# A change to a kernel

A Trainium2 kernel in raw Bass for eight cores. Each change is traced through the code before it is run; then its result is given, and at the end why.

## The inputs

The reference program's inputs, by name, type and shape, before any split over the cores:

~~~text
L0_attn_x: float32 [8, 512, 128]
L0_attn_w_q: float32 [128, 64]
L0_attn_w_k: float32 [128, 64]
L0_attn_w_v1: float32 [128, 64]
L0_attn_w_v2: float32 [64, 128]
L0_ffn_w_gate: int32 [384, 128]
L0_ffn_w_up: int32 [384, 128]
L0_ffn_w_down: int32 [128, 384]
L1_attn_gamma: float32 [128]
L1_attn_beta: float32 [128]
L1_attn_Wq: float32 [128, 1024]
L1_attn_Wv: float32 [128, 1024]
L1_attn_Wr: float32 [128, 1024]
L1_attn_u_bias: float32 [8, 128]
L1_attn_v_bias: float32 [8, 128]
L1_attn_Wout: float32 [1024, 128]
L1_attn_bout: float32 [128]
L1_ffn_w_gate: float32 [352, 128]
L1_ffn_w_up: float32 [352, 128]
L1_ffn_w_down: float32 [128, 352]
L2_attn_w_attn: float32 [128, 384]
L2_attn_w_proj: float32 [128, 128]
L2_attn_embk: float32 [128, 8]
L2_attn_embv: float32 [128, 8]
L2_ffn_w_gate: float32 [352, 128]
L2_ffn_w_up: float32 [352, 128]
L2_ffn_w_down: float32 [128, 352]
L3_attn_Wq_down: float32 [128, 1024]
L3_attn_Wk_down: float32 [128, 1024]
L3_attn_Wv_down: float32 [128, 1024]
L3_attn_Wq_up_c: float32 [64, 4]
L3_attn_Wq_up_e: float32 [64, 4]
L3_attn_Wk_up_c: float32 [64, 4]
L3_attn_Wk_up_e: float32 [64, 4]
L3_attn_Wv_up: float32 [64, 8]
L3_attn_Wc: float32 [128, 128]
L3_ffn_router_w: float32 [128, 8]
L3_ffn_router_b: float32 [8]
L3_ffn_expert_up: float32 [8, 512, 128]
L3_ffn_expert_down: float32 [8, 128, 512]
~~~

## The kernel

This version passes the check below. Parts that the changes do not touch are left out, as marked.

~~~python
from contextlib import ExitStack
import numpy as np
import concourse.bass as bass
from concourse import mybir
F32 = mybir.dt.float32
BF16 = mybir.dt.bfloat16
I32 = mybir.dt.int32
ALU = mybir.AluOpType
ACT = mybir.ActivationFunctionType
AX = mybir.AxisListType
P = 128
D = 128
B, S = 8, 512
NT = S // P
# ... lines 15 to 19 left out
E, FF = 8, 512
FC = FF // P
class Event:
    def __init__(self, scope, name, step=1):
        self.sem, self.step = scope.sem(name), step
    def at(self, n):
        return self.sem, n * self.step
class Slots:
    def __init__(self, scope, name, per):
        self.sem, self.per = scope.sem(name), per
    def at(self, i, n):
        return self.sem, i * self.per + n
# ... lines 32 to 38 left out
class Scope:
    def __init__(self, nc, stack, prefix):
        self.nc, self.stack, self.prefix = nc, stack, prefix
# ... lines 42 to 46 left out
    def sb(self, name, shape, dt=F32):
        return self.stack.enter_context(self.nc.sbuf_tensor(self.prefix + name, shape, dt))
    def ps(self, name, shape, dt=F32):
        return self.stack.enter_context(self.nc.psum_tensor(self.prefix + name, shape, dt))
# ... lines 51 to 53 left out
    def ev(self, name):
        return Event(self, name)
# ... lines 56 to 93 left out
        self.peak, self.scale, self.rscale = [m.sb("q_" + s, [P, n // 16]) for s in ("peak", "scale", "rscale")]
WARMING = 4
HN, HD = 16, 8
ITEMS = HN * NT
# ... lines 98 to 113 left out
def send_terms(eng, dram, parts, made, side, sem):
    whole = dram[:, :]
# ... lines 116 to 127 left out
def layers_0_and_1(nc, w, x_in, kept, x_out):
    H, F = 8, 128
# ... lines 130 to 140 left out
    with ExitStack() as stack:
# ... lines 142 to 158 left out
        low, total, inv = m.sb("low", [P, 2, NT]), m.sb("total", [P, 2, NT]), m.sb("inv", [P, NT])
        prob, probT = m.sb("prob", [P, 3, S]), m.sb("probT", [P, 2, S])
        g_th, g = m.sb("g_th", [P, S]), m.sb("g", [P, 2, S])
# ... lines 162 to 175 left out
        zeros = m.sb("zeros", [P, kept.W])
# ... lines 177 to 187 left out
        pY, pF, pG, pU = [m.ps(n, [P, S]) for n in ("pY", "pF", "pG", "pU")]
        pS, pP = m.ps("pS", [P, 2, S]), m.ps("pP", [P, 2, S])
        x_read = [m.sem(f"x_read{s}") for s in range(B)]
        first_loaded, loaded, pool_set = [m.sem(n) for n in ("first_loaded", "loaded", "pool_set")]
# ... lines 192 to 198 left out
        scored, low_made, exp_made = per("scored", NT), per("low_made", NT), per("exp_made", NT)
        probT_ready, probT_kept, attended = per("probT_ready", NT), per("probT_kept", NT), per("attended", NT)
# ... lines 201 to 255 left out
        with nc.Block() as block:
# ... lines 257 to 351 left out
            def _(dve):
# ... lines 353 to 393 left out
                def attention_out(i):
                    dve.wait_ge(*exp_made.at(i, NT))
                    if i:
                        dve.wait_ge(*s_made.at(i - 1, 1))
                    dve.reciprocal(inv[:, :], total[:, i % 2, :]).then_inc(inv_made.sem, 1)
                    dve.wait_ge(*inv_made.at(i, 1))
                    dve.wait_ge(*attended.at(i, NT))
                    if i:
                        dve.wait_ge(*gated.at(i - 1, 1))
                    dve.tensor_tensor(tokens(s_out[:, :]), tokens(pY[:, :]), inv[:, :].unsqueeze(2).to_broadcast([P, NT, D]), ALU.mult).then_inc(s_made.sem, 1)
# ... lines 404 to 410 left out
                def gate_out(i):
                    dve.wait_ge(*ffn_tanh.at(i, 1))
                    if i >= 2:
                        dve.wait_ge(*gated.at(i - 2, 1))
                    dve.scalar_tensor_tensor(g[:, i % 2, :], g_th[:, :], 1.0, pF[:, :], ALU.add, ALU.mult).then_inc(g_made.sem, 1)
# ... lines 416 to 571 left out
                def inverse(k):
                    dve.wait_ge(*exp1_made.at(k + 1))
                    if k >= 2:
                        dve.wait_ge(*normed.at(k - 1))
                    dve.reciprocal(inv1[:, k % 2, :], total1[:, k % 2, :]).then_inc(inv1_made.sem, 1)
# ... lines 577 to 603 left out
            def _(act):
# ... lines 605 to 620 left out
                def gate(i, c):
                    act.wait_ge(*gate_ready.at(i, c + 1))
                    act.activation(th[:, c % 2, :], pG[:, :], ACT.Tanh).then_inc(gate_tanh.sem, 1)
# ... lines 624 to 730 left out
                def exps1(k):
# ... lines 732 to 736 left out
                    for b in range(GROUP):
                        cut = slice(b * P, (b + 1) * P)
# ... lines 739 to 765 left out
                def keep_mix(k):
                    act.wait_ge(*mixed.at(k + 1))
                    act.activation(mixT[:, :, k * GT:(k + 1) * GT].rearrange("p h t -> p t h"), mix_bank(k).rearrange("p (t h) -> p t h", h=H),
                                   ACT.Identity, bias=betaT[:, :], scale=gammaT[:, :]).then_inc(mix_kept.sem, 1)
# ... lines 770 to 786 left out
                for c in range(HC4):
                    act.wait_ge(*hid1T_ready.at(c + 1))
                    rows_of = min(P, HID4 - c * P)
                    act.copy(hid1T[0:rows_of, c, :], (pG[:, :], pU[:, :], pT)[c][0:rows_of, :]).then_inc(hid1T_kept.sem, 1)
                act.wait_ge(*ffn1_ready.at(1))
                act.activation(g_th[:, :], pF[:, :], ACT.Tanh).then_inc(ffn1_tanh.sem, 1)
            @block.tensor
            def _(pe):
                def scores(i, t):
                    if t >= 2:
                        pe.wait_ge(*exp_made.at(i, t - 1))
                    elif i:
                        pe.wait_ge(*exp_made.at(i - 1, t + 3))
                    n = (t + 1) * P
                    pe.matmul(pS[:, t % 2, 0:n], qT[:, i % 2, t * P:n], xnT[:, i % 2, 0:n], start=True, stop=True)
                    pe.matmul(pS[:, t % 2, t * P:n], identb[:, :], maskb[:, :], start=False, stop=True,
                              skip_group_check=True).then_inc(scored.sem, 1)
                def turn(i, t):
                    pe.wait_ge(*exp_made.at(i, t + 1))
# ... lines 806 to 834 left out
                def attend(i, t):
                    pe.wait_ge(*probT_kept.at(i, t + 1))
                    if t == 0 and i:
                        pe.wait_ge(*s_made.at(i - 1, 1))
                    for u in range(t + 1):
                        last = pe.matmul(pY[:, t * P:(t + 1) * P], probT[:, t % 2, u * P:(u + 1) * P], v[:, i % 2, u, :],
                                         start=(u == 0), stop=(u == t))
                    last.then_inc(attended.sem, 1)
                def gate(i, c):
                    if i == 0 and c == 0:
                        pe.wait_ge(*ffn_made.at(1))
                    if c:
                        pe.wait_ge(*gate_made.at(i, c))
                    else:
                        pe.wait_ge(*q_kept.at(i, 1))
                    pe.matmul(pG[:, :], wg[:, c * P:(c + 1) * P], xnT[:, i % 2, :], start=True, stop=True).then_inc(gate_ready.sem, 1)
# ... lines 851 to 856 left out
                def down(i, t):
                    pe.wait_ge(*h_made.at(i, HC))
                    if t == 0 and i:
                        pe.wait_ge(*g_made.at(i - 1, 1))
                    for c in range(HC):
                        last = pe.matmul(pF[:, t * P:(t + 1) * P], hT[i % 2][:, c, t * P:(t + 1) * P], wd[:, c * D:(c + 1) * D],
                                         start=(c == 0), stop=(c == HC - 1))
                    if t == NT - 1:
                        last.then_inc(ffn_ready.sem, 1)
# ... lines 866 to 912 left out
                def turn_own():
                    pe.wait_ge(*xq_made.at(1))
                    pe.wait_ge(*exp_made.at(B - 1, NT))
# ... lines 916 to 931 left out
                pe.matmul(pY[:, D:2 * D], wqT[:, :], wkT[:, :], start=True, stop=True).then_inc(products_ready.sem, 1)
# ... lines 933 to 1013 left out
                pe.wait_ge(*exp_made.at(B - 1, NT))
# ... lines 1015 to 1124 left out
def layer2(nc, w, kept, x_in, x_out):
    SB, TB = 3, 3
# ... lines 1127 to 1129 left out
    W = kept.W
    straight = kept.straight
    SLOTS = kept.SLOTS
    STEP = S + P
    with ExitStack() as stack:
# ... lines 1135 to 1142 left out
        vz = m.sb("vz", [P, NT, HN, P // 2])
# ... lines 1144 to 1149 left out
        wc = m.sb("wc", [P, D])
# ... lines 1151 to 1157 left out
        nothing = m.sb("nothing", [P, 1])
        low, total, inv, invT = m.sb("low", [P, ITEMS]), m.sb("total", [P, P]), m.sb("inv", [P, P]), m.sb("invT", [P, P])
        prob, probT = m.sb("prob", [P, 3, (NT - 1) * STEP + W]), m.sb("probT", [P, 3, S])
# ... lines 1161 to 1163 left out
        inv_rows, yT = qf, kf
# ... lines 1165 to 1167 left out
        g_th, g_a = [z[:, :].rearrange("p (t d) -> p t d", t=NT) for z in (rest_q, rest_k)]
        pS, pT = m.ps("pS", [P, SB, S]), m.ps("pT", [P, TB, S])
        pY, pA = m.ps("pY", [P, S]), m.ps("pA", [P, S])
        gate_bank = lambda t: (pS[:, 0, :], pS[:, 1, :], pS[:, 2, :], pA[:, :])[t]
        up_bank = lambda t: (pT[:, 1, :], pY[:, :], pT[:, 0, :], pT[:, 2, :])[t]
        out_bank = lambda n: pS[:, (2, 0)[n], :]
# ... lines 1174 to 1176 left out
        def skewed(dram, h):
            whole = straight(dram, h)
            return bass.AP(whole.tensor, whole.offset + 1, [[W + 1, P], [P * W, NT], [1, R]])
        loaded, first_loaded, pool_set, dve_set = [m.sem(n) for n in ("loaded", "first_loaded", "pool_set", "dve_set")]
# ... lines 1181 to 1197 left out
        vz_cleared, v_kept = m.ev("vz_cleared"), m.ev("v_kept")
# ... lines 1199 to 1201 left out
        ffn_ready, g_tanh = m.ev("ffn_ready"), m.ev("g_tanh")
        places_ready, places_kept = m.ev("places_ready"), m.ev("places_kept")
        scored, low_made, exp_made = m.ev("scored"), m.ev("low_made"), m.ev("exp_made")
        far_made = m.ev("far_made")
        probT_ready, attended = m.ev("probT_ready"), m.ev("attended")
# ... lines 1207 to 1209 left out
        inv_spread, yT_made, s_ready = m.ev("inv_spread"), m.ev("yT_made"), m.ev("s_ready")
        chain = m.ev("chain")
        HH = HN // 2
# ... lines 1213 to 1231 left out
        bank_of = {one: r % TB for r, one in enumerate(turns)}
# ... lines 1233 to 1241 left out
        weights = [(last_k[:, :], w["L2_last_k"]), (place_k[:, :], w["L2_place_k"]), (place_last[:, :], w["L2_place_last"]),
                   (place_v[:, :], w["L2_place_v"]), (every_last_v[:, :], w["L2_last_v"][0, 0:HD].partition_broadcast(R)),
# ... lines 1244 to 1250 stand in the diff
                for dst, src in first_weights:
                    sp.dma_start(dst, src).then_inc(first_loaded, 16)
                for dst, src in weights:
                    sp.dma_start(dst, src).then_inc(loaded, 16)
                for side in (qs, ks):
                    sp.dma_start(side[KR6:, :, :].rearrange("p h t -> p (h t)"), w["no_terms"][0, :].partition_broadcast(P - KR6)).then_inc(rows_cleared.sem, 16)
# ... lines 1257 to 1266 left out
                def send_band(k):
                    if k >= SLOTS:
                        sp.wait_ge(*of_head(band_read, k - SLOTS))
                    sp.wait_ge(*exp_made.at(NT * (k + 1)))
                    whole = prob[:, k % 3, :]
# ... lines 1272 to 1305 left out
            def _(pool):
                pool.memset(half[:, :], -0.5).then_inc(pool_set, 1)
                pool.memset(eps[:, :], EPS).then_inc(pool_set, 1)
                pool.memset(q4.half_step[:, :], 0x1FFFFF).then_inc(pool_set, 1)
                pool.memset(place_wide[:, :, :], 0.0).then_inc(pool_set, 1)
                pool.memset(no_b[:, :], 0.0).then_inc(pool_set, 1)
                pool.memset(total[:, :], 1.0).then_inc(pool_set, 1)
                pool.memset(nothing[:, :], 0.0).then_inc(pool_set, 1)
                pool.memset(places[:, :], 0.0).then_inc(pool_set, 1)
                pool.memset(place_vz[:, :, :], 0.0).then_inc(pool_set, 1)
                pool.memset(prob[:, :, 0:P], 0.0).then_inc(pool_set, 1)
# ... lines 1317 to 1326 left out
                for n, (_, j) in enumerate(TERMS):
                    pool.dma_start(places[n * HD:(n + 1) * HD, :], place_p[j][:, :]).then_inc(spread, 16)
                pool.wait_ge(pool_set, 10)
            @block.vector
            def _(dve):
                dve.wait_ge(pool_set, 3)
# ... lines 1333 to 1355 left out
                dve.wait_ge(pool_set, 10)
# ... lines 1357 to 1370 left out
                def lowest(n):
# ... lines 1372 to 1375 left out
                    if t >= 2:
                        start = far[:, t % 2:t % 2 + 1]
                        dve.tensor_reduce(start, pS[:, n % SB, 0:near], AX.X, ALU.min).then_inc(far_made.sem, 1)
# ... lines 1379 to 1384 left out
                def keep(n):
                    dve.wait_ge(*probT_ready.at(n + 1))
                    if n >= 3:
                        dve.wait_ge(*attended.at(n - 2))
                    dve.tensor_copy(probT[:, n % 3, 0:k_of(n)], pT[:, bank_of["item", n], 0:k_of(n)]).then_inc(probT_kept_dve.sem, 1)
# ... lines 1390 to 1402 left out
                dve.wait_ge(*exp_made.at(ITEMS))
                dve.reciprocal(inv[:, :], total[:, :]).then_inc(inv_made.sem, 1)
# ... lines 1405 to 1408 left out
                dve.wait_ge(*g_tanh.at(1))
                out_of = lambda z: z.rearrange("p (t d) -> p t d", t=NT)
                link.then(dve.scalar_tensor_tensor(g_a[:, :, :], g_th[:, :, :], 1.0, out_of(pA[:, :]), ALU.add, ALU.mult))
                dve.wait_ge(*band_attended.at(HN))
                for n in range(2):
                    dve.tensor_tensor(yT[:, n * S // 2:(n + 1) * S // 2], pY[:, n * S // 2:(n + 1) * S // 2], inv_rows[:, n * S // 2:(n + 1) * S // 2], ALU.mult).then_inc(yT_made.sem, 1)
                for n in range(2):
                    mine = slice(n * NT // 2, (n + 1) * NT // 2)
                    dve.wait_ge(*s_ready.at(n + 1))
# ... lines 1418 to 1420 left out
            def _(act):
                act.wait_ge(pool_set, 7)
                act.copy(vz[:, :, :, :], nothing[:, :].to_broadcast([P, NT * HN * P // 2])).then_inc(vz_cleared.sem, 1)
                act.wait_ge(*xT_ready.at(1))
                act.copy(xnT[:, :], pS[:, 0, :]).then_inc(xT_kept.sem, 1)
                act.wait_ge(pool_set, 6)
                act.wait_ge(*made_places.at(2))
                for h in range(LEAD):
                    act.dma_start(place_wide[h * HD:(h + 1) * HD, h, :], place_k[:, :]).then_inc(wide_spread, 16)
                act.wait_ge(*proj_ready.at(1))
                act.copy(qf[:, :], pA[:, :]).then_inc(q_kept.sem, 1)
                act.wait_ge(*q_kept.at(1))
                act.copy(qp[:, 0, :], qf[:, :]).then_inc(q_first.sem, 1)
                act.wait_ge(*proj_ready.at(2))
                act.activation(kf[:, :], pS[:, 2, :], ACT.Identity, bias=minus_last[:, :], scale=-float(np.float32(HD ** -0.5))).then_inc(k_kept.sem, 1)
                act.wait_ge(*k_kept.at(1))
                act.copy(kp[:, 0, :], kf[:, :]).then_inc(k_first.sem, 1)
                def keep_places(h):
# ... lines 1439 to 1441 left out
                    act.copy(by_place[:, h % 2, :, :], pA[:, :].rearrange("p (t r) -> p t r", t=NT)).then_inc(places_kept.sem, 1)
                act.wait_ge(*xqT_ready.at(1))
                act.copy(xqT[:, :], pT[:, 2, :]).then_inc(xqT_kept.sem, 1)
                act.wait_ge(*proj_ready.at(3))
                act.wait_ge(*vz_cleared.at(1))
# ... lines 1447 to 1449 left out
                for t in range(NT):
# ... lines 1451 to 1455 left out
                    act.activation(th[:, t % 2, :], gate_bank(t)[:, 0:HID4], ACT.Tanh, scale=0.5).then_inc(gate_tanh.sem, 1)
                def exps(n):
                    h = n // NT
                    act.wait_ge(*low_made.at(n + 1))
                    if n == 0:
                        act.wait_ge(pool_set, 10)
# ... lines 1462 to 1464 left out
                    act.activation(prob[:, h % 3, at_prob(n):at_prob(n) + k_of(n)], pS[:, n % SB, 0:k_of(n)], ACT.Exp, bias=low[:, n:n + 1], scale=-1.0,
                                   accum_out=total[:, total_at(n):total_at(n) + 1]).then_inc(exp_made.sem, 1)
                def keep(n):
                    act.wait_ge(*probT_ready.at(n + 1))
                    if n >= 3:
                        act.wait_ge(*attended.at(n - 2))
                    act.copy(probT[:, n % 3, 0:k_of(n)], pT[:, bank_of["item", n], 0:k_of(n)]).then_inc(probT_kept_act.sem, 1)
                def keep_band(h):
# ... lines 1473 to 1475 left out
                    act.copy(bandT[:, h % 2, :], pT[:, bank_of["band", h], :]).then_inc(bandT_kept.sem, 1)
                def keep_hidden():
                    for c in range(HC4):
                        act.wait_ge(*hidT_ready.at(c + 1))
                        rows_of = min(P, HID4 - c * P)
                        act.copy(hidT[0:rows_of, c, :], pS[0:rows_of, c, :]).then_inc(hidT_kept.sem, 1)
                def gate():
                    act.wait_ge(*ffn_ready.at(1))
                    act.activation(g_th[:, :, :], pA[:, :].rearrange("p (t d) -> p t d", t=NT), ACT.Tanh, scale=0.5).then_inc(g_tanh.sem, 1)
# ... lines 1485 to 1498 left out
            def _(pe):
# ... lines 1500 to 1514 left out
                def by_places(h):
# ... lines 1516 to 1521 left out
                    for t in range(NT):
                        cut = slice(t * P, (t + 1) * P)
# ... lines 1524 to 1534 left out
                pe.wait_ge(pool_set, 6)
# ... lines 1536 to 1551 left out
                def scores(n):
                    h, t, k = n // NT, n % NT, k_of(n)
                    if n >= SB:
                        pe.wait_ge(*exp_made.at(n - SB + 1))
                    pe.matmul(pS[:, n % SB, 0:k], qs[:, h, t * P:k], ks[:, h, 0:k], start=True, stop=True)
                    pe.matmul(pS[:, n % SB, t * P:k], identb[:, :], maskb[:, :], start=False, stop=True,
                              skip_group_check=True).then_inc(scored.sem, 1)
                def turn(n):
                    pe.wait_ge(*exp_made.at(n + 1))
# ... lines 1561 to 1565 left out
                def attend(n):
                    h, t = n // NT, n % NT
                    kept_wait(pe, n)
                    for u in range(t + 1):
                        last = pe.matmul(pY[half_rows(h), t * P:(t + 1) * P], vz[:, u, h, :], probT[:, n % 3, u * P:(u + 1) * P],
                                         start=False, stop=True, skip_group_check=True)
                    last.then_inc(attended.sem, 1)
# ... lines 1573 to 1578 left out
                def attend_band(h):
# ... lines 1580 to 1582 left out
                    pe.matmul(pY[half_rows(h), :], place_vz[:, h, :], bandT[:, h % 2, :], start=False, stop=True,
                              skip_group_check=True).then_inc(band_attended.sem, 1)
                def turn_hidden():
                    pe.wait_ge(*exp_made.at(ITEMS))
# ... lines 1587 to 1593 left out
                def down():
                    pe.wait_ge(*hidT_kept.at(HC4))
                    for t in range(NT):
                        for c in range(HC4):
                            rows_of = min(P, HID4 - c * P)
                            last = pe.matmul(pA[:, t * D:(t + 1) * D], hidT[0:rows_of, c, t * P:(t + 1) * P], wd[0:rows_of, c, :],
                                             start=(c == 0), stop=(c == HC4 - 1))
                    last.then_inc(ffn_ready.sem, 1)
                def turn_inverse():
                    pe.wait_ge(*inv_made.at(1))
                    pe.transpose(pS[:, 0, 0:P], inv[:, :], ident[:, :]).then_inc(invT_ready.sem, 1)
# ... lines 1605 to 1611 left out
                for n in range(ITEMS + NT * LAG + 3):
# ... lines 1613 to 1627 left out
                    if 0 <= n - 5 < ITEMS:
                        attend(n - 5)
                    if (n - 3) % NT == 3 and 0 <= (n - 3) // NT - LAG < HN:
                        attend_band((n - 3) // NT - LAG)
                for n in range(2):
                    pe.wait_ge(*yT_made.at(n + 1))
                    for t in range(n * NT // 2, (n + 1) * NT // 2):
                        last = pe.matmul(out_bank(n)[:, t * P:(t + 1) * P], yT[:, t * P:(t + 1) * P], wc[:, :], start=True, stop=True)
                    last.then_inc(s_ready.sem, 1)
def layer3(nc, w, kept, x_in, x_out, result, result_sent):
    PIECES = 3
# ... lines 1639 to 1648 stand in the diff
        half, eps, table_out = m.sb("half", [P, NT]), m.sb("eps", [P, NT]), m.sb("table_out", [P, 1])
        stat, mv, rstd = m.sb("stat", [P, NT, 6]), m.sb("mv", [P, NT, 2]), m.sb("rstd", [P, NT])
        xn, xnT = m.sb("xn", [P, NT, D]), m.sb("xnT", [P, S])
# ... lines 1652 to 1662 stand in the diff
        hid = m.sb("hid", [P, 2, FC, S])
        acc, g_th, g_a = m.sb("acc", [P, NT, D]), m.sb("g_th", [P, NT, D]), m.sb("g_a", [P, NT, D])
# ... lines 1665 to 1674 stand in the diff
        terms_read = [m.sem(f"terms_read{c}") for c in range(CHUNKS)]
        stats_made = m.ev("stats_made")
        centred, rstd_made, xn_made = m.ev("centred"), m.ev("rstd_made"), m.ev("xn_made")
# ... lines 1678 to 1680 left out
        q_full, k_full, q_first, k_first, q_split, k_split = [m.ev(n) for n in ("q_full", "k_full", "q_first", "k_first", "q_split", "k_split")]
        vz_cleared, v_kept = m.ev("vz_cleared"), m.ev("v_kept")
        scored, low_made = m.ev("scored"), m.ev("low_made")
# ... lines 1684 to 1700 stand in the diff
            moe += [("up", e, c) for c in range(FC)] + [("down", e - 1, t) for t in range(NT)]
        first, last_of = 4 * FC, len(moe) - 2 * FC - 1
        plan = [("route", 0, 0)] + moe[:first]
# ... lines 1704 to 1710 left out
        with nc.Block() as block:
            @block.sync
            def _(sp):
# ... lines 1714 to 1727 left out
                for n in range(2):
                    mine = slice(n * NT // 2, (n + 1) * NT // 2)
                    sp.wait_ge(*x_made.at(n + 1))
                    sp.dma_start(result.rearrange("(t p) d -> p t d", p=P)[:, mine, :], x_out[:, mine, :]).then_inc(result_sent, 16)
                sp.wait_ge(result_sent, 16 * 2)
            @block.gpsimd
            def _(pool):
# ... lines 1735 to 1743 stand in the diff
                    pool.wait_ge(*rstd_made.at(1))
# ... lines 1745 to 1753 stand in the diff
                    for t in range(NT):
                        last = dve.bn_stats(stat[:, t, :], x_in[:, t, :])
                    last.then_inc(stats_made.sem, 1)
# ... lines 1757 to 1779 left out
                dve.tensor_reduce(ltop[:, :], lg_sum[:, :, :], AX.X, ALU.max, negate=True).then_inc(lg_top.sem, 1)
# ... lines 1781 to 1800 left out
                def add_expert(e):
                    dve.wait_ge(*down_ready.at(e + 1))
                    if e:
                        dve.wait_ge(*added.at(e))
                    for t in range(NT):
                        part, share = down_bank(e)[:, t * D:(t + 1) * D], comb[:, t, e:e + 1]
                        if e == 0:
                            last = dve.tensor_scalar(acc[:, t, :], part, share, None, ALU.mult)
                        else:
                            last = dve.scalar_tensor_tensor(acc[:, t, :], part, share, acc[:, t, :], ALU.mult, ALU.add)
                    last.then_inc(added.sem, 1)
                dve.wait_ge(pool_set, 4)
                for kind, n, part in plan:
                    if kind == "route":
                        route()
                    if kind == "score":
                        dve.wait_ge(*scored.at(n + 1))
                        dve.tensor_reduce(low[:, n:n + 1], score_bank(n)[:, 0:k_of(n)], AX.X, ALU.min).then_inc(low_made.sem, 1)
                    if kind == "turn_low":
                        dve.wait_ge(*lowT_ready.at(1))
                        split3(dve, link, X[5][0:ITEMS, 0:P], [z[:, :] for z in lowp], rest_low[:, :])
# ... lines 1822 to 1851 stand in the diff
                    link.then(dve.scalar_tensor_tensor(g_a[:, mine, :], g_a[:, mine, :], 0.5, out_bank(n).rearrange("p (t d) -> p t d", t=NT)[:, mine, :], ALU.mult, ALU.mult))
# ... lines 1853 to 1860 stand in the diff
                act.copy(qp[:, 0, :], qf[:, :]).then_inc(q_first.sem, 1)
                act.wait_ge(*lg_top.at(1))
                for t in range(NT):
                    last = act.activation(lg[:, t, :], lg_sum[:, t, :], ACT.Exp, bias=ltop[:, t:t + 1], accum_out=lsum[:, t:t + 1])
                last.then_inc(lg_exp.sem, 1)
                act.activation(table_out[:, :], half[:, 0:1], ACT.Gelu)
# ... lines 1867 to 1876 stand in the diff
                    act.wait_ge(*up_ready.at(n + 1))
# ... lines 1878 to 1899 stand in the diff
                    pe.matmul(X[4], weff[:, 4, :], weff[:, 0:4, :].rearrange("p n d -> p (n d)"), start=True, stop=True)
                pe.wait_ge(first_loaded, 16)
                pe.wait_ge(*xn_made.at(1))
                for t in range(NT):
                    last = pe.transpose(X[2][:, t * P:(t + 1) * P], xn[:, t, :], ident[:, :])
                last.then_inc(xT_ready.sem, 1)
                pe.wait_ge(*xT_kept.at(1))
                for n, bank in enumerate((0, 1, 3, 2)):
                    pe.matmul(X[bank], weff[:, n, :], xnT[:, :], start=True, stop=True).then_inc(proj_ready.sem, 1)
                    if n == 1:
                        for t in range(NT):
                            last = pe.matmul(pY[:, 0, t * E:(t + 1) * E], xnT[:, t * P:(t + 1) * P], rw[:, :], start=True, stop=True)
# ... lines 1912 to 1915 left out
                def scores(n):
# ... lines 1917 to 1927 left out
                    pe.matmul(score_bank(n)[:, t * P:k], identb[:, :], maskb[:, :], start=False, stop=True,
                              skip_group_check=True).then_inc(scored.sem, 1)
                def up(e, c):
# ... lines 1931 to 1937 left out
                    pe.matmul(up_bank(n), wup[:, e, c * P:(c + 1) * P], xnT[:, :], start=True, stop=True).then_inc(up_ready.sem, 1)
                def down(e, t):
                    if t == 0:
                        pe.wait_ge(*hid_made.at((e + 1) * FC))
                        if e >= 2:
                            pe.wait_ge(*added.at(e - 1))
                    if e == 0 and t == 0:
                        pe.wait_ge(down_loaded, 16)
                    for c in range(FC):
                        last = pe.matmul(down_bank(e)[:, t * D:(t + 1) * D], hid[:, e % 2, c, t * P:(t + 1) * P], wdown[:, e * FC + c, :],
                                         start=(c == 0), stop=(c == FC - 1))
                    if t == NT - 1:
                        last.then_inc(down_ready.sem, 1)
                def turn_low():
                    pe.wait_ge(*low_made.at(ITEMS))
                    pe.transpose(X[5][:, 0:P], low[:, :], ident[:, :]).then_inc(lowT_ready.sem, 1)
# ... lines 1954 to 1962 left out
                place_of = (0, S, 2 * S, S + 3 * P)
                def scores_by_key(h):
                    if h == 1:
                        pe.wait_ge(*added.at(E - 1))
                    for piece, tiles in enumerate(((0,), (1, 3), (2,))):
                        if h >= 2:
                            pe.wait_ge(*exp_made.at(PIECES * (h - 2) + piece + 1))
                        for u in tiles:
                            at = place_of[u] - piece * S
                            bank = X[h % 2 * PIECES + piece]
# ... lines 1973 to 2005 stand in the diff
    out = {}
    keep = lambda *names: out.update({n: a[n] for n in names})
    t = lambda z: np.ascontiguousarray(z.T)
    pad = lambda z: np.concatenate([z, np.zeros((HID4P - HID4, D), z.dtype)])
# ... lines 2010 to 2013 left out
    out["no_terms"] = np.zeros((1, HN * S), mybir.dt.np(BF16))
    out["ident"] = np.eye(P, dtype=np.float32)
    out["identb"] = np.eye(P).astype(mybir.dt.np(BF16))
# ... lines 2017 to 2029 left out
    H = P // 16
    head, slot = np.arange(H * B)[:, None] // B, np.arange(H * B)[:, None] % B
# ... lines 2032 to 2035 left out
    out["L1_place"] = np.concatenate([slot == col, np.float32(-BIG) * other]).astype(np.float32)
    out["L1_own_token"] = np.ascontiguousarray(np.tile(1 - other, (1, S * H // P)))
    keep("L2_attn_w_attn", "L2_attn_w_proj", "L2_ffn_w_down")
    ek, ev = a["L2_attn_embk"], a["L2_attn_embv"]
    out["L2_last_k"] = np.tile(ek[-1], HN).reshape(D, 1)
    out["L2_place_k"] = np.ascontiguousarray(ek[::-1].T)
    out["L2_place_last"] = ek[-1].reshape(HD, 1)
    out["L2_last_v"] = np.tile(ev[-1], HN).reshape(1, D)
    out["L2_place_v"] = np.ascontiguousarray(ev[::-1])
    out["L2_wg"], out["L2_wu"] = pad(a["L2_ffn_w_gate"]), pad(a["L2_ffn_w_up"])
    row, tile, c = np.arange(P)[:, None, None], np.arange(NT)[None, :, None], np.arange(P)[None, None, :]
# ... lines 2047 to 2053 stand in the diff
    ang = np.concatenate([ang, ang], axis=-1)
    cos, sin = np.ones((S, HD), np.float32), np.zeros((S, HD), np.float32)
    cos[:, 4:], sin[:, 4:] = np.cos(ang), np.sin(ang)
    cos, sin = np.tile(cos.T, (HN, 1)), np.tile(sin.T, (HN, 1))
    neg = np.float32(-1 / np.sqrt(HD))
# ... lines 2059 to 2061 left out
    out["L3_rb"] = a["L3_ffn_router_b"].reshape(1, 8)
    out["L3_earlier"] = np.ascontiguousarray(np.broadcast_to(np.tril(np.ones((8, 8), np.float32), -1), (P, 8, 8)))
    out["L3_upT"] = np.ascontiguousarray(a["L3_ffn_expert_up"].transpose(2, 0, 1))
# ... lines 2065 to 2071 stand in the diff
    spread = lambda z: np.ascontiguousarray(np.broadcast_to(z.astype(np.float32), (P, P // 16, B)))
    return {"x0": np.concatenate([x[core:], x[:core]]).reshape(B * S, D),
            "L1_is_own": spread((slot >= 1) & (core + slot >= B)),
            "L1_is_next": spread((slot >= 2) & (core + slot < B))}
class Kept:
    def __init__(self, nc, stack, early):
        sb = lambda until, name, shape: until.enter_context(nc.sbuf_tensor(name, shape, F32))
        self.x_after_1, self.x_after_2, self.x_after_3 = [sb(stack, f"x_after_{n}", [P, NT, D]) for n in (1, 2, 3)]
        self.hT = sb(stack, "hT", [P, HC4, S])
        self.ffn2 = ffn_views(self.hT)
        self.gates = sb(stack, "gates", [P, 2, S])
# ... lines 2083 to 2085 left out
        self.x_all = sb(early, "x_all", [P, B, NT, D])
        self.x_own = sb(early, "x_own", [P, NT, D])
        self.hT_all, self.hT_first = sb(early, "hT_all", [P, S * B]), sb(early, "hT_first", [P, 2, S])
# ... lines 2089 to 2095 stand in the diff
        return dram[slot % self.SLOTS, :].rearrange("(t p c) -> p t c", t=NT, c=self.W)
def build(nc, w, result):
    result_sent = nc.alloc_semaphore(name="result_sent")
    with ExitStack() as stack:
        with ExitStack() as early:
            kept = Kept(nc, stack, early)
            layers_0_and_1(nc, w, w["x0"], kept, kept.x_after_1)
        kept.for_layer3(nc, stack)
        layer2(nc, w, kept, kept.x_after_1, kept.x_after_2)
        layer3(nc, w, kept, kept.x_after_2, kept.x_after_3, result, result_sent)
# ... lines 2106 to 2117 left out
~~~

## The check

Each version is built for the chip and then run in the instruction-level simulator with its race detector on. The run must end, and the outputs must be finite and agree with the reference within bounds. A version can fail by a data race, a semaphore race, a deadlock, NaN or inf, wrong values, a read of memory that it has not written, or a refusal by the build. The simulator fills memory that was never written with NaN and refuses most reads of bytes that still belong to an earlier tile. The race detector takes semaphore waits and drains, with what follows from them, as order. Queue order serves between TensorE's matmuls and transposes, except in the row-tile case below; on another engine it does not order a compute instruction's write after an earlier compute instruction's read, whatever the distance. It also counts as data races, when nothing orders them, two engines on one PSUM bank and 32-partition quadrant, reads included; two matmuls from different row tiles of one tiling mode into one bank and quadrant; and two Pool instructions in which different Q7 cores both read or both write the same 16 partitions, the cores being counted from each operand's start partition. A wait on an engine's compute instruction covers its earlier compute instructions. Most reads of SBUF or PSUM bytes last written under another tensor's name are refused, padding included.

## Change 1, to the kernel above

~~~diff
--- before.py
+++ after.py
@@ -1244,7 +1244,7 @@
                    (identb[:, :], w["identb"]), (maskb[:, :], w["maskb"]), (spread_t[:, :, :], w["spread_t"]), (wc[:, :], w["L2_attn_w_proj"])]
         weights3 = [(kept.wup[:, e, :], w["L3_upT"][:, e, :]) for e in range(E)] + [(kept.rw[:, :], w["L3_ffn_router_w"]),
                     (kept.rb[:, :], w["L3_rb"][0, :].partition_broadcast(P)), (kept.earlier[:, :, :], w["L3_earlier"]),
-                    (kept.gather[:, :], w["gather"]), (kept.wc3[:, :], w["L3_attn_Wc"])]
+                    (kept.gather[:, :], w["gather"]), (kept.wc3[:, :, :], w["L3_wc_rows"])]
         with nc.Block() as block:
             @block.sync
             def _(sp):
@@ -1639,10 +1639,12 @@
     with ExitStack() as stack:
         m = Scope(nc, stack, "d_")
         ident, identb, maskb = m.sb("ident", [P, P]), m.sb("identb", [P, P], BF16), m.sb("maskb", [P, P], BF16)
-        HH = HN // 2
-        vz = m.sb("vz", [P, NT * 2 * HH * P])
+        BANKS, SIDE, TURNED = 2, 4, 6
+        CW = P // SIDE
+        bank_of, slot_of = lambda h: h // (2 * SIDE), lambda h: h // SIDE % 2
+        side_rows = lambda h: slice(h % SIDE * CW, (h % SIDE + 1) * CW)
+        vz = m.sb("vz", [P, NT, HN, CW])
         wup, weff, wc, rw, rb, earlier, gather = kept.wup, kept.weff, kept.wc3, kept.rw, kept.rb, kept.earlier, kept.gather
-        v_at = lambda u, h: vz[:, (u * HN + h) * P:(u * HN + h + 1) * P]
         cosq, sinq, cosk, sink = [m.sb(n, [P, S]) for n in ("cosq", "sinq", "cosk", "sink")]
         lg_sum, wdown = m.sb("lg_sum", [P, NT, E]), m.sb("wdown", [P, E * FC, D])
         nothing = m.sb("nothing", [P, 1])
@@ -1652,11 +1654,11 @@
         rot_a, rot_b, qf, kf, rest_q, rest_k = [m.sb(n, [P, S]) for n in ("rot_a", "rot_b", "qf", "kf", "rest_q", "rest_k")]
         qp, kp = m.sb("qp", [P, 3, S], BF16), m.sb("kp", [P, 3, S], BF16)
         qs, ks = kept.qs, kept.ks
-        sums = m.sb("sums", [P, S])
         low, rest_low = m.sb("low", [P, P]), m.sb("rest_low", [ITEMS, P])
         lowp = [m.sb(f"lowp{j}", [ITEMS, P], BF16) for j in range(3)]
-        probT = m.sb("probT", [P, 3, 3 * S])
-        y_kept, yT = m.sb("y_kept", [P, S]), m.sb("yT", [P, S])
+        KEYS = 2 * S + 2 * P
+        probT = m.sb("probT", [P, TURNED, KEYS])
+        y_kept, inv, yT = m.sb("y_kept", [P, BANKS, S]), m.sb("inv", [P, S]), m.sb("yT", [P, BANKS, S])
         lg, pr, comb = [m.sb(n, [P, NT, E]) for n in ("lg", "pr", "comb")]
         ltop, lsum, linv = m.sb("ltop", [P, NT]), m.sb("lsum", [P, NT]), m.sb("linv", [P, NT])
         more, same, rank = m.sb("more", [P, NT, E, E]), m.sb("same", [P, NT, E, E]), m.sb("rank", [P, NT, E])
@@ -1665,10 +1667,10 @@
         pX, pY = m.ps("pX", [P, 6, S]), m.ps("pY", [P, 2, S])
         X = [pX[:, n, :] for n in range(6)]
         up_bank = lambda n: X[n % 3]
-        down_bank = lambda e: X[3 + e % 2]
+        down_bank = lambda e: X[3 + e % 2] if e < E - 1 else pY[:, 1, :]
         score_bank = lambda n: (X[5], pY[:, 0, :], pY[:, 1, :])[n % 3]
         spread_bank = lambda t: (X[0], X[1], X[2], X[5])[t]
-        out_bank = lambda n: (X[3], pY[:, 0, :])[n]
+        out_bank = lambda n: X[3 + n]
         q_dram, k_dram = [nc.dram_tensor(f"d_{n}", (KR6, HN * S), BF16).ap() for n in ("q_terms", "k_terms")]
         loaded, pool_set = m.sem("loaded"), m.sem("pool_set")
         q_sent, k_sent = m.sem("q_sent"), m.sem("k_sent")
@@ -1684,17 +1686,20 @@
         lowT_ready, low_split, low_sent = m.ev("lowT_ready"), m.ev("low_split"), m.sem("low_sent")
         scored_by_key, exp_made, attended = m.ev("scored_by_key"), m.ev("exp_made"), m.ev("attended")
         first_loaded, down_loaded = m.sem("first_loaded"), m.sem("down_loaded")
-        halves_kept = m.ev("halves_kept")
-        sums_made, sums_spread, yT_made, s_ready = m.ev("sums_made"), m.ev("sums_spread"), m.ev("yT_made"), m.ev("s_ready")
+        early_kept, late_kept = m.ev("early_kept"), m.ev("late_kept")
+        early_spread, early_inverted, early_made = m.ev("early_spread"), m.ev("early_inverted"), m.ev("early_made")
+        sums_spread, inverted, yT_made, s_ready = m.ev("sums_spread"), m.ev("inverted"), m.ev("yT_made"), m.ev("s_ready")
         lg_ready, lg_top, lg_exp = m.ev("lg_ready"), m.ev("lg_top"), m.ev("lg_exp")
         up_ready, hid_made = m.ev("up_ready"), m.ev("hid_made")
         down_ready, added = m.ev("down_ready"), m.ev("added")
         g_tanh = m.ev("g_tanh")
         chain, x_made = m.ev("chain"), m.ev("x_made")
-        def v_columns(half_of, width, column, step):
-            whole = vz[:, :]
-            return bass.AP(whole.tensor, whole.offset + half_of * HH * P + column,
-                           [list(whole.ap[0]), [2 * HH * P, NT], [P + step, HH], [1, width]])
+        def v_columns(slot, column, width):
+            whole = vz[:, :, :, :]
+            return bass.AP(whole.tensor, whole.offset + slot * SIDE * CW + column,
+                           [list(whole.ap[0]), [2 * SIDE * CW, NT * BANKS], [CW, SIDE], [1, width]])
+        def v_made(slot):
+            return X[5].rearrange("p (z s g d) -> p z s g d", s=2, g=SIDE, d=HD)[:, :, slot, :, :]
         k_of = lambda n: (n % NT + 1) * P
         moe = [("up", e, c) for e in range(2) for c in range(FC)] + [("down", 0, t) for t in range(NT)]
         for e in range(2, E):
@@ -1735,9 +1740,8 @@
                 pool.memset(half[:, :], -0.5).then_inc(pool_set, 1)
                 pool.memset(eps[:, :], EPS).then_inc(pool_set, 1)
                 pool.memset(low[:, ITEMS:], 0.0).then_inc(pool_set, 1)
-                pool.memset(sums[:, :], 0.0).then_inc(pool_set, 1)
                 pool.memset(nothing[:, :], 0.0).then_inc(pool_set, 1)
-                pool.wait_ge(pool_set, 5)
+                pool.wait_ge(pool_set, 4)
                 def roots():
                     pool.wait_ge(*centred.at(1))
                     pool.tensor_tensor(rstd[:, :], mv[:, :, 1], eps[:, :], ALU.add).then_inc(rstd_made.sem, 1)
@@ -1745,9 +1749,9 @@
                     pool.tensor_tensor(rstd[:, :], rstd[:, :], half[:, :], ALU.pow).then_inc(rstd_made.sem, 1)
                 roots()
                 pool.wait_ge(*vz_cleared.at(1))
-                for half_of in range(2):
-                    pool.memset(v_columns(half_of, 1, HH * HD if half_of == 0 else 0, 1), 1.0).then_inc(pool_set, 1)
-                pool.wait_ge(pool_set, 7)
+                for slot in range(2):
+                    pool.memset(v_columns(slot, 2 * HD + slot, 1), 1.0).then_inc(pool_set, 1)
+                pool.wait_ge(pool_set, 6)
             @block.vector
             def _(dve):
                 def normalise():
@@ -1822,30 +1826,36 @@
                         dve.sem_inc(low_split.sem, 1)
                     if kind == "down" and part == NT - 1:
                         add_expert(n)
-                dve.wait_ge(*attended.at(HH))
-                dve.reciprocal(sums[HH * HD:HH * HD + HH, :], pY[HH * HD:HH * HD + HH, 0, :])
-                dve.wait_ge(*attended.at(HN))
-                def inverse(t):
-                    cut = slice(t * P, (t + 1) * P)
-                    dve.reciprocal(sums[0:HH, cut], pY[0:HH, 1, cut]).then_inc(sums_made.sem, 1)
-                def attention_out(t):
-                    cut = slice(t * P, (t + 1) * P)
-                    dve.wait_ge(*halves_kept.at(2))
-                    dve.wait_ge(*sums_spread.at(t + 1))
-                    dve.tensor_tensor(yT[:, cut], y_kept[:, cut], spread_bank(t)[:, cut], ALU.mult).then_inc(yT_made.sem, 1)
                 def gate_out():
                     dve.wait_ge(*g_tanh.at(1))
                     link.then(dve.scalar_tensor_tensor(g_a[:, :, :], g_th[:, :, :], 1.0, acc[:, :, :], ALU.add, ALU.mult))
+                def early_bank():
+                    dve.wait_ge(*attended.at(2 * NT))
+                    dve.tensor_copy(y_kept[:, 0, :], pY[:, 0, :]).then_inc(early_kept.sem, 1)
+                    dve.wait_ge(*early_spread.at(1))
+                    dve.reciprocal(inv[:, :], pY[:, 0, :]).then_inc(early_inverted.sem, 1)
+                    dve.wait_ge(*early_inverted.at(1))
+                    dve.tensor_tensor(yT[:, 0, :], y_kept[:, 0, :], inv[:, :], ALU.mult).then_inc(early_made.sem, 1)
+                def inverse(t):
+                    cut = slice(t * P, (t + 1) * P)
+                    dve.wait_ge(*sums_spread.at(t + 1))
+                    dve.reciprocal(inv[:, cut], spread_bank(t)[:, cut]).then_inc(inverted.sem, 1)
+                def attention_out(t):
+                    cut = slice(t * P, (t + 1) * P)
+                    dve.wait_ge(*inverted.at(t + 1))
+                    dve.tensor_tensor(yT[:, 1, cut], y_kept[:, 1, cut], inv[:, cut], ALU.mult).then_inc(yT_made.sem, 1)
+                add_expert(E - 1)
+                gate_out()
+                early_bank()
+                dve.wait_ge(*early_made.at(1))
                 inverse(0)
                 inverse(1)
+                attention_out(0)
                 inverse(2)
+                attention_out(1)
                 inverse(3)
-                add_expert(E - 1)
-                attention_out(0)
-                attention_out(1)
                 attention_out(2)
                 attention_out(3)
-                gate_out()
                 for n in range(2):
                     mine = slice(n * NT // 2, (n + 1) * NT // 2)
                     dve.wait_ge(*s_ready.at(n + 1))
@@ -1853,8 +1863,8 @@
                     dve.tensor_tensor(x_out[:, mine, :], g_a[:, mine, :], x_in[:, mine, :], ALU.add).then_inc(x_made.sem, 1)
             @block.scalar
             def _(act):
-                act.wait_ge(pool_set, 5)
-                act.copy(vz[:, :], nothing[:, :].to_broadcast([P, NT * 2 * HH * P])).then_inc(vz_cleared.sem, 1)
+                act.wait_ge(pool_set, 4)
+                act.copy(vz[:, :, :, :], nothing[:, :].to_broadcast([P, NT * HN * CW])).then_inc(vz_cleared.sem, 1)
                 act.wait_ge(*xT_ready.at(1))
                 act.copy(xnT[:, :], X[2]).then_inc(xT_kept.sem, 1)
                 act.wait_ge(*q_full.at(1))
@@ -1867,10 +1877,10 @@
                 act.wait_ge(*k_full.at(1))
                 act.copy(kp[:, 0, :], kf[:, :]).then_inc(k_first.sem, 1)
                 act.wait_ge(*proj_ready.at(5))
-                act.wait_ge(pool_set, 7)
+                act.wait_ge(pool_set, 6)
                 act.wait_ge(*vz_cleared.at(1))
-                for half_of in range(2):
-                    last = act.copy(v_columns(half_of, HD, half_of * HH * HD, HD), X[5].rearrange("p (t g h d) -> p t g h d", t=NT, g=2, d=HD)[:, :, half_of, :, :])
+                for slot in range(2):
+                    last = act.copy(v_columns(slot, slot * HD, HD), v_made(slot))
                 last.then_inc(v_kept.sem, 1)
                 for n in range(E * FC):
                     e, c = n // FC, n % FC
@@ -1878,22 +1888,24 @@
                     if e >= 2 and c == 0:
                         act.wait_ge(*down_ready.at(e - 1))
                     act.activation(hid[:, e % 2, c, :], up_bank(n), ACT.Gelu).then_inc(hid_made.sem, 1)
-                def keep_half(half_of):
-                    mine = slice(half_of * HH * HD, (half_of + 1) * HH * HD)
-                    act.wait_ge(*attended.at(HH * (half_of + 1)))
-                    act.copy(y_kept[mine, :], pY[mine, half_of, :]).then_inc(halves_kept.sem, 1)
+                def keep_late(t):
+                    cut = slice(t * P, (t + 1) * P)
+                    act.wait_ge(*attended.at(NT * NT))
+                    act.copy(y_kept[:, 1, cut], pY[:, 1, cut]).then_inc(late_kept.sem, 1)
+                def gate():
+                    act.wait_ge(*added.at(E))
+                    act.activation(g_th[:, :, :], acc[:, :, :], ACT.Tanh, scale=0.5).then_inc(g_tanh.sem, 1)
                 for h in range(HN):
-                    if h == HH + 2:
-                        keep_half(0)
-                    if h >= 3:
-                        act.wait_ge(*attended.at(h - 2))
+                    if h == SIDE:
+                        gate()
+                    if h >= TURNED:
+                        act.wait_ge(*attended.at(NT * ((h - TURNED) // SIDE + 1)))
                     for piece in range(PIECES):
                         act.wait_ge(*scored_by_key.at(PIECES * h + piece + 1))
                         width = S if piece < 2 else 2 * P
-                        act.activation(probT[:, h % 3, piece * S:piece * S + width], X[h % 2 * PIECES + piece][:, 0:width], ACT.Exp, scale=-1.0).then_inc(exp_made.sem, 1)
-                keep_half(1)
-                act.wait_ge(*added.at(E))
-                act.activation(g_th[:, :, :], acc[:, :, :], ACT.Tanh, scale=0.5).then_inc(g_tanh.sem, 1)
+                        act.activation(probT[:, h % TURNED, piece * S:piece * S + width], X[h % 2 * PIECES + piece][:, 0:width], ACT.Exp, scale=-1.0).then_inc(exp_made.sem, 1)
+                for t in range(NT):
+                    keep_late(t)
             @block.tensor
             def _(pe):
                 for _ in range(WARMING - 1):
@@ -1973,33 +1985,54 @@
                             pe.matmul(bank[:, at:at + S - u * P], ks[:, h, u * P:(u + 1) * P], qs[:, h, u * P:S], start=True, stop=True)
                             last = pe.matmul(bank[:, at:at + P], maskb[:, :], identb[:, :], start=False, stop=True, skip_group_check=True)
                         last.then_inc(scored_by_key.sem, 1)
-                def attend(h):
-                    pe.wait_ge(*exp_made.at(PIECES * (h + 1)))
-                    for u in range(NT):
-                        at = place_of[u]
-                        last = pe.matmul(pY[:, h // HH, u * P:S], v_at(u, h), probT[:, h % 3, at:at + S - u * P],
-                                         start=(h % HH == 0 and u == 0), stop=(h % HH == HH - 1 and u == NT - 1),
-                                         skip_group_check=True)
+                def attend(j, u):
+                    at = place_of[u]
+                    for h in range(j * SIDE, (j + 1) * SIDE):
+                        last = pe.matmul(pY[side_rows(h), bank_of(h), u * P:S], vz[:, u, h, :], probT[:, h % TURNED, at:at + S - u * P],
+                                         start=(slot_of(h) == 0 and u == 0), stop=(slot_of(h) == 1 and u == NT - 1),
+                                         tile_position=(0, side_rows(h).start), skip_group_check=True)
                     last.then_inc(attended.sem, 1)
+                def spread_early():
+                    pe.wait_ge(*early_kept.at(1))
+                    pe.matmul(pY[:, 0, :], gather[:, :], y_kept[:, 0, :], start=True, stop=True).then_inc(early_spread.sem, 1)
+                def spread_sums(t):
+                    cut = slice(t * P, (t + 1) * P)
+                    pe.wait_ge(*late_kept.at(t + 1))
+                    pe.matmul(spread_bank(t)[:, cut], gather[:, :], y_kept[:, 1, cut], start=True, stop=True).then_inc(sums_spread.sem, 1)
                 pe.wait_ge(*hid_made.at(E * FC))
                 pe.wait_ge(low_sent, 48)
-                for h in range(HN + 1):
-                    if h < HN:
-                        scores_by_key(h)
-                    if h:
-                        attend(h - 1)
-                for t in range(4):
+                scores_by_key(0)
+                scores_by_key(1)
+                for t in range(NT):
                     down(E - 1, t)
+                scores_by_key(2)
+                scores_by_key(3)
+                for j in range(NT):
+                    more = j + 1 < NT
+                    if more:
+                        scores_by_key(SIDE * (j + 1))
+                        scores_by_key(SIDE * (j + 1) + 1)
+                    pe.wait_ge(*exp_made.at(PIECES * SIDE * (j + 1)))
+                    if j == 2:
+                        pe.wait_ge(*added.at(E))
+                    attend(j, 0)
+                    if more:
+                        scores_by_key(SIDE * (j + 1) + 2)
+                    for u in range(1, NT):
+                        attend(j, u)
+                    if more:
+                        scores_by_key(SIDE * (j + 1) + 3)
+                    if j == 2:
+                        spread_early()
                 for t in range(NT):
-                    cut = slice(t * P, (t + 1) * P)
-                    if t + 4 < NT:
-                        down(E - 1, t + 4)
-                    pe.wait_ge(*sums_made.at(t + 1))
-                    pe.matmul(spread_bank(t)[:, cut], gather[:, :], sums[:, cut], start=True, stop=True).then_inc(sums_spread.sem, 1)
+                    spread_sums(t)
+                pe.wait_ge(*early_made.at(1))
                 for n in range(2):
                     for t in range(n * NT // 2, (n + 1) * NT // 2):
+                        cut = slice(t * P, (t + 1) * P)
+                        pe.matmul(out_bank(n)[:, cut], yT[:, 0, cut], wc[:, 0, :], start=True, stop=False)
                         pe.wait_ge(*yT_made.at(t + 1))
-                        last = pe.matmul(out_bank(n)[:, t * P:(t + 1) * P], yT[:, t * P:(t + 1) * P], wc[:, :], start=True, stop=True)
+                        last = pe.matmul(out_bank(n)[:, cut], yT[:, 1, cut], wc[:, 1, :], start=False, stop=True)
                     last.then_inc(s_ready.sem, 1)
 def host_arrays(inputs):
     a = {k: np.ascontiguousarray(v) for k, v in inputs.items()}
@@ -2047,7 +2080,7 @@
     out["spread_t"] = (row == tile * 32 + c // HD).astype(np.float32)
     for n in ("q", "k", "v"):
         out[f"L3_W{n}T"] = np.ascontiguousarray(a[f"L3_attn_W{n}_down"].reshape(D, 8, 2, 64).transpose(2, 3, 1, 0).reshape(P, 8, D))
-    for n in ("Wq_up_c", "Wq_up_e", "Wk_up_c", "Wk_up_e", "Wv_up", "Wc"):
+    for n in ("Wq_up_c", "Wq_up_e", "Wk_up_c", "Wk_up_e", "Wv_up"):
         out[f"L3_attn_{n}"] = a[f"L3_attn_{n}"]
     inv_freq = (1.0 / np.float32(10000.0) ** (np.arange(0, 4, 2, dtype=np.float32) / np.float32(4))).astype(np.float32)
     ang = (np.arange(S, dtype=np.float32)[:, None] * inv_freq[None, :]).astype(np.float32)
@@ -2065,7 +2098,15 @@
     out["L3_downT"] = np.ascontiguousarray(a["L3_ffn_expert_down"].transpose(2, 0, 1).reshape(4, P, 8, D).transpose(1, 2, 0, 3).reshape(P, 32, D))
     out["L3_minus"] = np.full((3, HN * S), -1, mybir.dt.np(BF16))
     r, c = np.arange(P)[:, None], np.arange(P)[None, :]
-    out["gather"] = (((r < 8) & (c >= 64) & ((c - 64) // HD == r)) | ((r >= 64) & (c < 64) & (c // HD == r - 64))).astype(np.float32)
+    side, inner = r // 32, r % 32
+    out["gather"] = ((c // 32 == side) & ((inner == 16) & ((c % 32 < HD) | (c % 32 == 16) | (c % 32 > 17)) | (inner == 17) & ((c % 32 // HD == 1) | (c % 32 == 17)))).astype(np.float32)
+    row = np.arange(P)
+    wc_rows = np.zeros((P, 2, D), np.float32)
+    for bank in range(2):
+        for slot in range(2):
+            mine = row[row % 32 // HD == slot]
+            wc_rows[mine, bank, :] = a["L3_attn_Wc"][(bank * 8 + slot * 4 + mine // 32) * HD + mine % HD]
+    out["L3_wc_rows"] = wc_rows
     return out
 def core_arrays(x, core):
     slot = np.arange(B)
@@ -2089,7 +2130,7 @@
         self.ln_dram = nc.dram_tensor("ln_rows", (S * B, D), F32).ap()
     def for_layer3(self, nc, stack):
         sb = lambda until, name, shape: until.enter_context(nc.sbuf_tensor(name, shape, F32))
-        self.wup, self.wc3, self.rw, self.rb = sb(stack, "wup", [P, E, FF]), sb(stack, "wc3", [P, D]), sb(stack, "rw3", [P, E]), sb(stack, "rb3", [P, E])
+        self.wup, self.wc3, self.rw, self.rb = sb(stack, "wup", [P, E, FF]), sb(stack, "wc3", [P, 2, D]), sb(stack, "rw3", [P, E]), sb(stack, "rb3", [P, E])
         self.earlier, self.gather = sb(stack, "earlier3", [P, E, E]), sb(stack, "gather3", [P, P])
         self.qs, self.ks = [stack.enter_context(nc.sbuf_tensor(name, [P, HN, S], BF16)) for name in ("q_terms", "k_terms")]
     def straight(self, dram, slot):
~~~

### Trace

1. Hunks in order.
- weights3: `kept.wc3` becomes three-dimensional, loaded from `w["L3_wc_rows"]`; the entry count is unchanged.
- Layer 3 geometry: `BANKS, SIDE, TURNED = 2, 4, 6`, `CW` = 32, `vz` [P,4,16,32].
- `sums` goes; `probT` [P,6,1280], `y_kept` and `yT` [P,2,S], new `inv` [P,S].
- `down_bank(7)` = pY bank 1; `out_bank(n)` = X[3+n].
- Events: `early_*`, `late_kept` and `inverted` arrive; `halves_kept` and `sums_made` go. `v_columns` is rewritten and `v_made` is new.
- Pool: one memset fewer, two ones-memsets; `pool_set` reaches 4, then 6.
- DVE tail: `early_bank`, per-tile `inverse`/`attention_out`, `gate_out` moved early.
- ACT: clear, V copies, `gate` at h = 4, six-slot exps, `keep_late`.
- PE: four-head `attend(j, u)`, `down(7)` moved early, two spreads, two-part output projection.
- Host: `gather`, `L3_wc_rows`. Kept: `wc3` [P,2,D].

2. Does the `v_columns` pattern stay inside `vz` and hit the right heads? A row has 4·16·32 = 2048 elements. The offset is slot·128 + column, with dims [256,8], [32,4], [1,width]. Head h = 8·bank + 4·slot + g starts at 256·bank + 128·slot + 32·g inside a 512-element tile, so z = 2u + bank is right. The last element for slot 1, column 17 is 128+17+7·256+3·32 = 2033, below 2048. V fills columns 0–7 (slot 0) or 8–15 (slot 1); the one is at column 16 or 17. `v_made` splits 512 as 8·2·4·8, matching t, head, d. Both sides of the copy are [P,8,4,8].

3. `pool_set`: half, eps, low and nothing make 4. ACT reads `nothing` after `act.wait_ge(pool_set, 4)`. The ones-memsets follow `pool.wait_ge(*vz_cleared.at(1))` and bring it to 6. ACT waits for 6 and its own clear before the V copies, so clear, ones and V are ordered. DVE's printed wait of 4 is met. Other waits on this semaphore in omitted lines cannot be checked. PE reads `vz` only after `exp_made`, which ACT increments after all of that, so all 32 columns are written by then.

4. Space: `vz` falls 32768 to 8192 B, `probT` rises 18432 to 30720, `y_kept` and `yT` gain 2048 each, `inv` replaces `sums` at equal size, and `wc3` gains 512. Layer 3 shrinks by 7680 B. Layer 2 gains only 512 B through `wc3`; its total cannot be formed.

5. PE before attention. It waits `hid_made` 32 and `low_sent` 48. `scores_by_key(0)` writes X[0..2], whose last ACT readers `hid_made` covers. `scores_by_key(1)` waits `added.at(7)`, covering X[3] and X[4]; X[5] was read by the `lowp` split before the low transfer. Is pY bank 1 free for `down(7)`? Its readers were the `low` reductions, all 64 of which `turn_low` waits for with `low_made.at(ITEMS)`. `down` also waits `added.at(6)`, and `down_ready` reaches 8.

6. DVE `add_expert(7)` reads pY bank 1 after `down_ready` 8 and makes `added` 8. PE's next writer of that bank is `attend(2, 0)`, preceded by `if j == 2: pe.wait_ge(*added.at(E))`. Meanwhile groups 0 and 1 write bank 0 only, so no bank is shared. ACT's `gate` at h = 4 waits `added` 8, which needs only PE work issued before `scores_by_key(2)`. `gate_out` then waits `g_tanh`, which covers `acc` as well.

7. Is there a deadlock in the attention loop? j=0: scores 4 and 5 need exps of heads 2 and 3 (`exp_made` 9 and 12); `attend(0,0)`; scores 6 needs head 4; the attends bring `attended` to 4; scores 7 needs head 5. ACT h = 6 needs `attended` 4, already reached. j=1: scores 8 and 9 need heads 6 and 7 (threshold 4); scores 10 and 11 need heads 8 and 9 (4). `attended` reaches 8. j=2: scores 12 and 13 need heads 10 and 11, which need `attended` 8; scores 14 and 15 need heads 12 and 13 (8). `attended` becomes 12. j=3: `exp_made` 48 includes heads 14 and 15, which wait for 12. Every threshold is reached before PE needs the result.

8. Reuse of `probT`: head h overwrites slot h%6, last holding h−6, in group (h−6)//4. The wait is 4·((h−6)//4+1), the end of that group's fourth `attend`. For h = 15 it is 12, covering head 9. Offsets 0, 512, 1024, 896 with lengths 512, 384, 256, 128 fill 1280 exactly and match the written widths 512, 512, 256.

9. Accumulation: each matmul has M = 32 at rows 0, 32, 64 or 96. `start` is true only for slot 0, u = 0, and the Trainium skill's PSUM page limits that clearing to the bank and the quadrants written. So the four sides do not clear one another. Head 0's u=0 overwrites all 512 columns; u=1..3 and head 4 add. The slot columns are disjoint apart from zeros. K is 128, so there is one row tile and several column tiles, which may share a bank on different partitions. `tile_position=(0, 0/32/64/96)` agrees with the output start partitions.

10. Early bank: DVE waits `attended` 8 and copies pY bank 0. PE writes that bank again only after `early_kept`, in `spread_early`. DVE's reciprocal waits `early_spread`, and the multiply waits `early_inverted`. Could `inverse(0)` overwrite `inv` under that multiply? `dve.wait_ge(*early_made.at(1))` stands between them. PE blocks on `early_kept` while DVE needs nothing later than `attended` 8 and `g_tanh`; no cycle.

11. Zero divisors: `gather` sends row 16 of a side to columns 0–7, 16 and 18–31, and row 17 to columns 8–15 and 17. Every output column receives a positive sum, so no reciprocal is infinite. Rows 18–31 of `y_kept` are written zeros, giving 0 times finite.

12. Late bank: `keep_late(t)` waits `attended` 16, after all exps on ACT. `spread_sums` writes X[0], X[1], X[2], X[5], whose exps are covered by `exp_made` 48. `inverse(t)` waits `sums_spread`; `attention_out(t)` waits `inverted.at(t + 1)`. ACT's copy of `y_kept[:, 1, cut]` reaches DVE through `late_kept` and then `sums_spread`. ACT reads pY bank 1 while PE and DVE are in X banks or bank 0.

13. Output: X[3] and X[4] are separate from the spread banks, and head 15's exps are done. For each tile, `start=True` then `start=False` are adjacent in the same bank, and the next tile's start clears bits only after the previous sum is complete. `early_made` and `yT_made` cover both operands. DVE reads X[3] after `s_ready` 1 while PE writes X[4].

14. `L3_wc_rows`: row 32·side + 8·slot + d takes Wc row (8·bank + 4·slot + side)·8 + d, the head placed there. Other rows are zero, so the ratio 1 in rows 16 and 17 contributes nothing. The new local `more` sits in the PE function and leaves DVE's tensor of that name alone.

15. No fault was found. The riskiest new access is `attend(2, 0)` overwriting pY bank 1 after expert 7's sums, and `pe.wait_ge(*added.at(E))` closes it. What remains is omitted lines that might use removed names, layer 2's extra 512 B, and the builder's view of 32-column fp32 tiles. The forecast is a pass.

Verdict before the run: it passes the check (chance of passing: 86 in 100).

### Result

The version passed the check. It also gave the right result on a Trainium2 chip.

## Why change 1 passed

A near version failed with a data race:

~~~text
PsumBankConflict: PSUM bank conflict (core 0): Activation READ(d_pY) and the earlier PE WRITE(d_pY) both use PSUM bank 7, partitions 0-31, and nothing orders them: the earlier instruction is PE instruction #1908 and engine Activation is only synchronized with PE instructions through #1907.
Prior Instruction I-6231 :  PE Matmult out=[dt.float32@d_pY_set+640:[[1024, 32], [1, 384]]] in=[dt.float32@d_probT_set+512:[[7680, 128], [1, 384]], dt.float32@d_vz_set+896:[[2048, 128], [1, 32]]] start_tensor_calc=False stop_tensor_calc=False tile_size=(128, 32) tile_position=(0, 0) 
[cut]
~~~

From that version to this one:

~~~diff
--- before.py
+++ after.py
@@ -1891,5 +1891,5 @@
                 def keep_late(t):
                     cut = slice(t * P, (t + 1) * P)
-                    act.wait_ge(*attended.at(3 * NT + t + 1))
+                    act.wait_ge(*attended.at(NT * NT))
                     act.copy(y_kept[:, 1, cut], pY[:, 1, cut]).then_inc(late_kept.sem, 1)
                 def gate():
@@ -2019,17 +2019,12 @@
                     if more:
                         scores_by_key(SIDE * (j + 1) + 2)
-                    attend(j, 1)
-                    if not more:
-                        spread_sums(0)
-                    attend(j, 2)
-                    if not more:
-                        spread_sums(1)
-                    attend(j, 3)
+                    for u in range(1, NT):
+                        attend(j, u)
                     if more:
                         scores_by_key(SIDE * (j + 1) + 3)
                     if j == 2:
                         spread_early()
-                spread_sums(2)
-                spread_sums(3)
+                for t in range(NT):
+                    spread_sums(t)
                 pe.wait_ge(*early_made.at(1))
                 for n in range(2):
~~~

The easiest place to break is the evacuation of the late bank, `pY[:, 1, :]`, one 128-column tile at a time. With causal masking, tile 0 is final after `attend(3, 0)`, because later `attend(3, u)` write only `u * P:S`. But those writes stay in the same PSUM bank. The message and the Trainium skill's PSUM page give the same rule: two engines on one bank and 32-partition quadrant collide even at disjoint columns.

The near version waited `attended.at(3 * NT + t + 1)`, which is 13 for t = 0. Its message names the write. Output offset 640 is bank 1, column 128, with 384 columns. `vz` offset 896 is 512 + 12·32, so u = 1, h = 12. `probT` offset 512 is slot 12 % 6 = 0 at `place_of[1]`. That is the first matmul of `attend(3, 1)`, PE #1908. Activation was ordered only through #1907, likely the last matmul of `attend(3, 0)`. The read is likely `keep_late(0)`.

Here `keep_late` waits `attended.at(NT * NT)`, 16, the last increment of all. After it PE never writes `pY` bank 1: `spread_sums` goes to X[0], X[1], X[2], X[5], and the output projection to X[3], X[4]. The spreads moved behind all `attend` calls, since each now needs 16; left between them, they would wait on a later PE increment (not run).

The trace in hindsight. Step 12 decides the case: `keep_late(t)` "waits `attended` 16", and PE is then in X banks. It did not state that a per-tile wait would collide although the columns are disjoint. Step 15 ranked `attend(2, 0)` against `added.at(E)` as riskiest, a real hazard that is also closed, but not the one the near version hit. The pass settles the doubts of step 15 about removed names in left-out lines, layer 2's 512 B and 32-column fp32 tiles. Steps 3, 4 and 15 name their dependence on left-out lines. The deadlock walk of step 7 recounts correctly: thresholds 4, 4, 8, 8, 12. The chip run gave the right result too.

To carry over. When a change copies finished columns of a PSUM accumulator out tile by tile, check that the reader's wait covers the last matmul into that bank and quadrant, not only the last into the columns read, unless the later matmuls wait for the copy.
